# A change to a kernel

A Trainium2 kernel in raw Bass. Each change is traced through the code before it is run; then its result is given, and at the end why.

## The inputs

The reference program's inputs, by name, type and shape:

~~~text
L0_attn_x: float32 [16, 256, 256]
L0_attn_w_q: float32 [256, 256]
L0_attn_b_q: float32 [256]
L0_attn_w_k: float32 [256, 256]
L0_attn_b_k: float32 [256]
L0_attn_w_v: float32 [256, 256]
L0_attn_b_v: float32 [256]
L0_attn_w_g: float32 [256, 256]
L0_attn_b_g: float32 [256]
L0_attn_w_o: float32 [256, 256]
L0_attn_b_o: float32 [256]
L0_attn_gn_weight: float32 [256]
L0_attn_gn_bias: float32 [256]
L0_ffn_router_w: float32 [8, 256]
L0_ffn_gate_up_proj: float32 [8, 256, 1024]
L0_ffn_down_proj: float32 [8, 512, 256]
L0_ffn_shared_gate_w: float32 [256, 512]
L0_ffn_shared_up_w: float32 [256, 512]
L0_ffn_shared_down_w: float32 [512, 256]
~~~

## The kernel

This version passes the check below. Parts that the changes do not touch are left out, as marked.

~~~python
from contextlib import ExitStack
import numpy as np
import concourse.bass as bass
from concourse import mybir
F32 = mybir.dt.float32
F32R = mybir.dt.float32r
I32 = mybir.dt.int32
ALU = mybir.AluOpType
ACT = mybir.ActivationFunctionType
X = mybir.AxisListType.X
P = 128
SEQS, SEQ, D = 16, 256, 256
HEADS = 8
HD = D // HEADS
HALF = HD // 2
PAIRS = SEQS // 2
TOK = 2 * SEQ
TILES = TOK // P
NTILE = SEQS * SEQ // P
KT = D // P
EXPERTS, FF = 8, 512
FT = FF // P
SLOTS = NTILE + EXPERTS - 1
TOKENS = SEQS * SEQ
EARLY = NTILE - TILES - (EXPERTS - 1)
ROWS = 5
# ... lines 27 to 31 left out
HALF_FF = FF // 2
PARTED = {3: (0, 1), 4: (2, 3), 5: (4, 5), 6: (6, 7)}
SEATS = (EXPERTS - 1) * TOKENS + SLOTS * P
SEAT = 3
EPS = 1e-5
# ... lines 37 to 44 stand in the diff
            return nc.dram_tensor(name, shape, dt, kind="Internal").ap()
        def f32(ap):
            return ap.bitcast(F32)
        def tensors(stack):
            return lambda name, shape, dt=F32: stack.enter_context(nc.sbuf_tensor(name, shape, dt))
# ... lines 50 to 53 left out
        sb = tensors(ctx)
        ident = sb("ident", [P, P])
        causal = sb("causal", [P, P])
        before = sb("before", [P, P], F32R)
# ... lines 58 to 64 left out
        bias_g = sb("bias_g", [P, KT])
# ... lines 66 to 78 stand in the diff
        x1_last = sb("x1_last", [P, TILES, D])
# ... lines 80 to 98 left out
        logits = sb("logits", [P, TILES, EXPERTS])
        top = sb("top", [P, TILES])
        hot = sb("hot", [P, TILES, EXPERTS], F32R)
# ... lines 102 to 113 left out
        with ExitStack() as pairs:
            x1T = tensors(pairs)("x1T", [P, 2, KT, TOK], F32R)
# ... lines 116 to 118 left out
        with places:
            p_sb = tensors(places)
            wsgu = p_sb("wsgu", [P, 2, 2, KT, FF], F32R)
            x_res = p_sb("x_res", [P, TILES, D])
            dn_raw = p_sb("dn_raw", [P, FT * D])
# ... lines 124 to 137 stand in the diff
            v = p_sb("v", [P, TILES, D])
            sims = p_sb("sims", [P, 4, 2, 3, P])
            retT = p_sb("retT", [P, 2, TOK])
            hT_lo2 = p_sb("hT_lo2", [P, 2, TOK], F32R)
            y = p_sb("y", [P, TILES, D])
# ... lines 143 to 149 stand in the diff
        w_gu_hi = sb("w_gu_hi", [P, EXPERTS, KT, 2 * FF], F32R)
# ... lines 151 to 157 left out
        with ExitStack() as early:
            e_sb = tensors(early)
            e_rest = e_sb("e_rest", [P, 2 * TOK])
            raw_gu = e_sb("raw_gu", [P, 2, KT, FF])
        sb = tensors(ctx)
# ... lines 163 to 167 left out
        with ExitStack() as early:
            e_sb = tensors(early)
            with ExitStack() as raw:
# ... lines 171 to 177 stand in the diff
        ln2_e = sb("ln2_e", [P, 2])
# ... lines 179 to 186 left out
        ln_r = sb("ln_r", [P, TILES])
        nm = sb("nm", [P, TILES])
        nmr = sb("nmr", [P, TILES])
        duo = [ctx.enter_context(nc.psum_tensor(f"duo{i}", [P, 2, 512], F32)) for i in range(4)]
# ... lines 191 to 200 left out
        def gate_bank(t, k):
            if t == 0:
                return duo[3][:, k, :]
            return duo[2][:, 1, :] if t == 1 else duo[1][:, k, :]
        def x1_duo(f):
# ... lines 206 to 211 stand in the diff
            return ctx.enter_context(nc.semaphore(name))
        class sig:
# ... lines 214 to 217 left out
            c_in = new("c_in")
            r_in = new("r_in")
            wq_in = new("wq_in")
            wk_in = new("wk_in")
            wv_in = new("wv_in")
# ... lines 223 to 228 stand in the diff
            blank_ok = new("blank_ok")
# ... lines 230 to 235 left out
            prod_ok = new("prod_ok")
# ... lines 237 to 239 left out
            v_ok = new("v_ok")
# ... lines 241 to 260 left out
            z_ok = new("z_ok")
# ... lines 262 to 264 left out
            lnr_ok = new("lnr_ok")
# ... lines 266 to 271 left out
            x1T_lo = new("x1T_lo")
# ... lines 273 to 275 left out
            h_top = new("h_top")
# ... lines 277 to 286 stand in the diff
            zero_ok = new("zero_ok")
            zrow_out = new("zrow_out")
            free_out = new("free_out")
            route = new("route")
# ... lines 291 to 331 left out
        def at(value):
            return max(value, 0)
        def has(i):
            return 0 <= i < PAIRS
# ... lines 336 to 357 left out
        def over(ap, n):
            return bass.AP(ap.tensor, ap.offset, [list(ap.ap[0]), [0, n], *[list(a) for a in ap.ap[1:]]])
        def each(ap, n):
            return bass.AP(ap.tensor, ap.offset, [*[list(a) for a in ap.ap], [0, n]])
# ... lines 362 to 370 left out
        def _(sp):
# ... lines 372 to 386 left out
            sp.dma_start(x_in[:, :, :], x_t[1].rearrange("p (k n) -> p k n", k=KT)).then_inc(sig.xin, 16)
            sp.wait_ge(sig.rot_in[3], 16)
# ... lines 389 to 401 stand in the diff
            sp.dma_start(x1[:, 0, P:2 * P], squares[:, 3 * P:4 * P]).then_inc(sig.r_in, 16)
            sp.dma_start(priority[:, :], squares[:, 4 * P:4 * P + EXPERTS]).then_inc(sig.r_in, 16)
            sp.dma_start(slot_no[:, :], squares[:, 4 * P + EXPERTS:4 * P + EXPERTS + SLOTS]).then_inc(sig.r_in, 16)
            o = 4 * P + EXPERTS + SLOTS
            sp.dma_start(region[:, :], squares[:, o:o + EXPERTS]).then_inc(sig.r_in, 16)
            sp.dma_start(start[:, TILES, :], squares[:, o:o + EXPERTS]).then_inc(sig.r_in, 16)
            sp.dma_start(seats[:, :, :], token_seats.rearrange("p (t c) -> p t c", c=SEAT)).then_inc(sig.r_in, 16)
            sp.dma_start(seat_d, free_seats).then_inc(sig.free_out, 16)
            def gate_up_in(e):
                sp.dma_start(w_gu[:, e, :, :], gate_up[e].rearrange("(k p) n -> p k n", p=P))\
                    .then_inc(sig.egu_in[e], 16)
            gate_up_in(EXPERTS - 2)
            def step(t):
                if t and has(t + 1):
                    sp.wait_ge(sig.xT_lo, KT * (t + 1))
                    sp.dma_start(x_in[:, :, :], x_t[t + 1].rearrange("p (k n) -> p k n", k=KT)).then_inc(sig.xin, 16)
# ... lines 418 to 516 left out
        def _(act):
# ... lines 518 to 525 left out
            def x_hi(t):
                for k in range(KT):
# ... lines 528 to 531 left out
                    nc.scalar.activation(xT_of(t)[:, 0, k, :], x_in[:, k, :], ACT.Copy).then_inc(sig.xT_hi, 1)
            x_hi(0)
# ... lines 534 to 543 stand in the diff
                nc.scalar.activation(sims[:, j % 4, :, 1, :], sim_duo(a, j)[:, :, P:2 * P], ACT.Copy)\
# ... lines 545 to 554 left out
            def x1_hi(f):
# ... lines 556 to 562 stand in the diff
                    nc.scalar.activation(x1T[:, 0, k, :], x1T_duo(f)[:, k, :], ACT.Copy).then_inc(sig.x1T_hi, 1)
            def gate_act(t, parts=range(KT)):
                for k in parts:
                    act.wait_ge(sig.bias_g_in, 16)
                    act.wait_ge(sig.g_ps, KT * t + k + 1)
# ... lines 568 to 577 stand in the diff
                act.wait_ge(sig.h_rest, at(min(FT * f + j - 1, FT * (PAIRS - 2))))
# ... lines 579 to 606 left out
            def expert_hi(e):
# ... lines 608 to 619 left out
                nc.scalar.activation(w_gu_hi[:, e, :, :], w_gu[:, e, :, :], ACT.Copy).then_inc(sig.ew_hi, 1)
            def down_top(e):
                act.wait_ge(sig.dn_raw_in, 16 * (e + 1))
                if e:
                    act.wait_ge(sig.dn_top_out, 16 * e)
# ... lines 625 to 635 stand in the diff
            for t in range(1, PAIRS + 2):
# ... lines 637 to 658 left out
# ... lines 659 to 665 stand in the diff
# ... lines 666 to 680 left out
                if has(f):
# ... lines 682 to 696 left out
                    if t == PAIRS:
# ... lines 698 to 703 stand in the diff
# ... lines 704 to 706 left out
                    if t == 1:
                        act.wait_ge(sig.r_in, 16 * N_IN)
# ... lines 709 to 737 left out
            for part in range(2):
                cols = slice(HALF_FF * part, HALF_FF * (part + 1))
# ... lines 740 to 747 left out
        def _(pool):
# ... lines 749 to 754 stand in the diff
            def turn(t, g):
                pool.wait_ge(sig.swap_ok, 2 * t + g + 1)
# ... lines 757 to 762 stand in the diff
                    nc.gpsimd.tensor_tensor(xT_of(1)[:, 1, k, :], x_in[:, k, :], f32(xT_of(1)[:, 0, k, :]), ALU.subtract)\
                        .then_inc(sig.xT_lo, 1)
            def group_rstd(a):
                pool.wait_ge(sig.var_ok, 2 * a + 2)
                nc.gpsimd.tensor_scalar(var_e[:, :], var[:, :], EPS, None, ALU.add).then_inc(sig.eps_ok, 1)
# ... lines 768 to 823 left out
            def take_seats(p):
# ... lines 825 to 830 stand in the diff
# ... lines 831 to 857 left out
# ... lines 858 to 865 stand in the diff
                known = xz_d[0:TOKENS - TOK, :] if s < EARLY else xz_d
                pool.indirect_dma_start(xz[:, s % ROWS, :], None, known,
                                        bass.IndirectOffsetOnAxis(ap=seat[:, s, 0:1], axis=0))\
                    .then_inc(sig.xz_in[s % ROWS], 16)
# ... lines 870 to 904 left out
        def _(dve):
# ... lines 906 to 929 left out
            def masked(a, quad):
                for j in range(2 * quad, 2 * quad + 2):
                    dve.wait_ge(sig.s_off, 8 * a + j + 1)
                    dve.wait_ge(sig.av_ps, at(4 * a + j // 2 - 1))
# ... lines 934 to 944 stand in the diff
                    dve.wait_ge(sig.x1T_hi, KT * f + k + 1)
                    nc.vector.tensor_tensor(x1T[:, 1, k, :], x1T_duo(f)[:, k, :], f32(x1T[:, 0, k, :]), ALU.subtract)\
                        .then_inc(sig.x1T_lo, 1)
# ... lines 948 to 976 left out
            def shared_product(f, j):
# ... lines 978 to 980 left out
                to = s_act[:, j % 2, :] if h_parts(f) else hT[:, j, :]
# ... lines 982 to 988 left out
            def shared_sum(p, i):
                dve.wait_ge(sig.dn_ps, 2 * p + i + 1)
                dve.wait_ge(sig.x1_ok, TILES * (p + 1))
                dve.wait_ge(sig.zs_out, 16 * p)
                nc.vector.tensor_tensor(
                    zs[:, 2 * i:2 * i + 2, :], duo[2][:, i, :].rearrange("p (q n) -> p q n", q=2),
                    x1_of(p)[:, 2 * i:2 * i + 2, :], ALU.add)\
                    .then_inc(sig.zs_ok, 1)
# ... lines 997 to 1005 stand in the diff
                for q in tiles:
                    dve.wait_ge(sig.z_ok, 2 * p + q // 2 + 1)
                    nc.vector.bn_stats(stats[:, q, :], x_res[:, q, :]).then_inc(sig.st_ok, 1)
# ... lines 1009 to 1013 left out
            def expert_lo(e, n):
                dve.wait_ge(sig.ew_hi, n)
                nc.vector.tensor_tensor(w_gu[:, e, :, :].bitcast(F32R), w_gu[:, e, :, :], f32(w_gu_hi[:, e, :, :]),
                                        ALU.subtract).then_inc(sig.ew_lo, 1)
            def shared_weights_lo():
                dve.wait_ge(sig.w_hi, 5)
# ... lines 1020 to 1028 stand in the diff
                shared_product(f, 0)
# ... lines 1030 to 1083 left out
            def plan_late():
# ... lines 1085 to 1097 left out
                nc.vector.tensor_reduce(slot_r[:, EARLY:SLOTS], skipped[:, 0:late, :], X, ALU.add).then_inc(sig.plan, 1)
                dve.wait_ge(sig.plan, 28)
                nc.vector.tensor_copy(slot_ei[:, EARLY:SLOTS], slot_e[:, EARLY:SLOTS]).then_inc(sig.plan_ok, 1)
                nc.vector.tensor_tensor(slot_row[:, EARLY:SLOTS], slot_row[:, EARLY:SLOTS], slot_r[:, EARLY:SLOTS], ALU.add)\
                    .then_inc(sig.plan, 1)
# ... lines 1103 to 1118 stand in the diff
                    .then_inc(sig.route, 1)
                dve.wait_ge(sig.route, at(ROUTE * p + 4))
                nc.vector.tensor_reduce(first_of[:, :], ranked[:, :, :], X, ALU.max).then_inc(sig.route, 1)
                dve.wait_ge(sig.route, at(ROUTE * p + 5))
# ... lines 1123 to 1147 left out
            def rest_of_qk(side):
                dve.wait_ge(sig.w_hi, side + 1)
# ... lines 1150 to 1158 stand in the diff
# ... lines 1159 to 1163 left out
            nc.vector.tensor_reduce(mean_v[:, :, :], v_heads, X, ALU.add).then_inc(sig.center, 1)
            nc.vector.tensor_reduce(mean_b[:, :], b_heads, X, ALU.add).then_inc(sig.center, 1)
            dve.wait_ge(sig.center, 2)
            for k in range(KT):
# ... lines 1168 to 1178 stand in the diff
            products(0, 3)
            swap(0, 1)
            dve.wait_ge(sig.ident_in, 16 * 2)
            for t in range(1, PAIRS + 2):
# ... lines 1183 to 1204 left out
                if has(t):
# ... lines 1206 to 1214 stand in the diff
                    masked(t, 1)
# ... lines 1216 to 1264 left out
                if t == 1:
                    v_biased(t + 1)
# ... lines 1267 to 1276 stand in the diff
                        shared_sum(f, 1)
# ... lines 1278 to 1317 left out
            def last_act(part):
                cols = slice(HALF_FF * part, HALF_FF * (part + 1))
# ... lines 1320 to 1367 left out
        def _(pe):
            mm = nc.tensor.matmul
            def three(out_, left, right, kt, start=True, stop=True):
                for k in range(kt):
                    for n, (a, b) in enumerate(PASSES):
                        last = mm(out_, left(a, k), right(b, k), start=start and k == 0 and n == 0,
                                  stop=stop and k == kt - 1 and n == len(PASSES) - 1)
                return last
            def project(t, s):
                side, g = s % 2, s // 2
                if t == 0 and s == 0:
                    pe.wait_ge(sig.xin, 16)
                    pe.wait_ge(sig.wq_in, 16)
                    for k in range(KT):
                        last = mm(q_k_bank(t, s), raw_qk[:, 0, k, P * g:P * (g + 1)], x_in[:, k, :],
                                  start=k == 0, stop=k == KT - 1)
                    last.then_inc(sig.qk_ps, 1)
                    return
                if t == 0:
                    pe.wait_ge(sig.xT_hi, KT)
                    pe.wait_ge(sig.w_hi, side + 1)
                    for n, (a, b) in enumerate(PASSES):
                        if n == 1:
                            pe.wait_ge(sig.xT_lo, KT)
                        if n == 2:
                            pe.wait_ge(sig.w_lo, side + 1)
                        for k in range(KT):
                            last = mm(q_k_bank(t, s), wqk[:, side, a, k, P * g:P * (g + 1)], xT_of(t)[:, b, k, :],
                                      start=n + k == 0, stop=n == len(PASSES) - 1 and k == KT - 1)
                    last.then_inc(sig.qk_ps, 1)
                    return
                pe.wait_ge(sig.xT_lo, KT * (t + 1))
# ... lines 1400 to 1409 stand in the diff
                    pe.wait_ge(sig.prod_ok, 4 * t + s - 1)
                three(q_k_bank(t, s), lambda part, k: wqk[:, side, part, k, P * g:P * (g + 1)],
                      lambda part, k: xT_of(t)[:, part, k, :], KT).then_inc(sig.qk_ps, 1)
            def similarities(a, quad):
                b, g = quad % 2, quad // 2
                pe.wait_ge(sig.turned_ok, 2 * a + g + 1)
                if quad == 0:
# ... lines 1417 to 1422 stand in the diff
                for kb in range(2):
# ... lines 1424 to 1434 left out
            def values(a, n):
                b, g = n % 2, n // 2
                pe.wait_ge(sig.s_diag, 8 * a + 2 * n + 2)
                if b == 0:
# ... lines 1439 to 1444 stand in the diff
                for kb in range(2):
# ... lines 1446 to 1454 left out
            def first_v():
                def passes(q, chosen):
# ... lines 1457 to 1471 stand in the diff
                    first_v()
                    return
# ... lines 1474 to 1493 stand in the diff
                pe.wait_ge(sig.retT_ok, 2 * (a + 1))
                pe.wait_ge(sig.s_diag, 8 * (a + 1))
                if has(a + 1):
                    pe.wait_ge(sig.prod_ok, 4 * (a + 2))
# ... lines 1498 to 1502 left out
            def x1_transposes(f):
# ... lines 1504 to 1523 left out
                else:
                    for k in range(KT):
# ... lines 1526 to 1543 stand in the diff
                                pe.wait_ge(sig.v_ok, 2 * (f + 3))
# ... lines 1545 to 1550 left out
                    else:
# ... lines 1552 to 1563 stand in the diff
                    pe.wait_ge(sig.counts_ok, 2)
                w = TILES * EXPERTS
                flat = hot[:, :, :].rearrange("p t e -> p (t e)")
                mm(x1_duo(f)[:, 1, 2 * w:3 * w], before[:, :], flat, start=True, stop=True)
                mm(x1_duo(f)[:, 1, 3 * w:4 * w], ones[:, :], flat, start=True, stop=True).then_inc(sig.rank_ps, 1)
            def y_transposes(a):
                pe.wait_ge(sig.rn_ok, 2 * (a + 1))
                for k in range(KT):
                    for q in range(TILES):
                        last = nc.tensor.transpose(duo[3][:, k, q * P:(q + 1) * P], y[:, q, k * P:(k + 1) * P], ident[:, :])
# ... lines 1574 to 1581 stand in the diff
                        last = nc.tensor.transpose(duo[3][:, 0, k * P:(k + 1) * P], xz[:, s % ROWS, k * P:(k + 1) * P], ident[:, :])
                    last.then_inc(sig.xsT_ps, 1)
            def shared_down(f, half):
# ... lines 1585 to 1596 left out
                if half == 0:
                    if f == PAIRS - 1:
# ... lines 1599 to 1604 stand in the diff
# ... lines 1605 to 1614 left out
            def output(a):
                pe.wait_ge(sig.c_in, 16 * 4)
                pe.wait_ge(sig.yT_ok, KT * (a + 1))
# ... lines 1618 to 1634 stand in the diff
# ... lines 1635 to 1637 left out
# ... lines 1638 to 1645 stand in the diff
                a, f = t - 1, t - 2
                if has(a):
                    for n in range(4):
                        if t != 2:
# ... lines 1650 to 1655 stand in the diff
# ... lines 1656 to 1666 left out
                if t == 1:
                    gate_project(t, [0])
                    for n in range(4):
                        similarities(t, n)
                        if n == 0:
                            gate_project(t, [1])
                        else:
# ... lines 1674 to 1686 stand in the diff
# ... lines 1687 to 1711 left out
            halves = (ehT, ehT_lo)
# ... lines 1713 to 1803 left out
def tables():
# ... lines 1805 to 1812 left out
    rotation = np.zeros((4, 2, HALF, 2, 2, 2, SEQ))
# ... lines 1814 to 1820 left out
    squares = np.zeros((P, 4 * P + EXPERTS + SLOTS + EXPERTS), f)
# ... lines 1822 to 1828 left out
    token_seats = np.zeros((P, NTILE, SEAT), np.int32)
    token_seats[:, :, 0:2] = (np.arange(NTILE)[None, :] * P + r[:, None])[:, :, None]
    free_seats = np.zeros((SEATS, SEAT), np.int32)
    free_seats[:, 0] = TOKENS
    spare = np.arange(SEATS)
    spare = 2 * np.minimum(spare // TOKENS, EXPERTS - 1) * P + spare % (2 * P)
# ... lines 1835 to 1840 left out
def kernel(**inputs):
# ... lines 1842 to 1845 left out
    def give(name, a):
        arrays[name] = a
        args.append(nc.dram_tensor(name, a.shape, mybir.dt.from_np(a.dtype), kind="ExternalInput").ap())
    for name in _INS:
# ... lines 1850 to 1854 left out
        if name in ("L0_attn_b_g", "L0_attn_gn_weight", "L0_attn_gn_bias"):
            a = np.ascontiguousarray(a.reshape(KT, P).T).reshape(D)
        if name == "L0_ffn_router_w":
            a = np.ascontiguousarray(a.reshape(EXPERTS, KT, P).transpose(2, 1, 0)).reshape(P, KT * EXPERTS)
# ... lines 1859 to 1864 stand in the diff
# ... lines 1865 to 1867 left out
~~~

## The check

Each version is built for the chip and then run in the instruction-level simulator with its race detector on. The run must end, and the outputs must be finite and agree with the reference within bounds. A version can fail by a data race, a semaphore race, a deadlock, NaN or inf, wrong values, a read of memory that it has not written, or a refusal by the build. The simulator fills memory that was never written with NaN and refuses most reads of bytes that still belong to an earlier tile.

## Change 1, to the kernel above

~~~diff
--- before.py
+++ after.py
@@ -37,8 +37,9 @@
 N_IN = 8
 ROUTE = 13
 PASSES = ((0, 0), (0, 1), (1, 0))
+DR = D + EXPERTS
 def build(nc, x, w_q, b_q, w_k, b_k, w_v, b_v, w_g, b_g, w_o, b_o, gn_w, gn_b, router_w,
-          gate_up, down, sh_gate, sh_up, sh_down, x_t, rotation, squares, token_seats, free_seats, out):
+          gate_up, down, sh_gate, sh_up, sh_down, x_t, w_o_t, b_o_col, rotation, squares, token_seats, free_seats, out):
     ctx = ExitStack()
     with ctx:
         def scratch(name, shape, dt=F32):
@@ -66,13 +67,16 @@
         bias_o = sb("bias_o", [P, D])
         norm_w = sb("norm_w", [P, KT])
         norm_b = sb("norm_b", [P, KT])
-        wr = sb("wr", [P, KT, 2, EXPERTS], F32R)
         raw_r = sb("raw_r", [P, KT, EXPERTS])
+        minus_part = sb("minus_part", [P, 1])
+        xr = sb("xr", [P, 3, TILES, EXPERTS])
+        top_raw = sb("top_raw", [P, TILES])
         mean_v = sb("mean_v", [P, KT, HEADS])
         mean_b = sb("mean_b", [P, HEADS])
         with ExitStack() as outputs:
-            wo = tensors(outputs)("wo", [P, KT, D])
+            wo = tensors(outputs)("wo", [P, KT, DR])
         ehT_lo = sb("ehT_lo", [P, FT, P], F32R)
+        past_wo = sb("past_wo", [P, KT * EXPERTS])
         wsd = sb("wsd", [P, FT, D])
         with ExitStack() as gates:
             gateT = tensors(gates)("gateT", [P, 2, KT, TOK])
@@ -124,14 +128,20 @@
             dn_top = p_sb("dn_top", [P, FT * D], F32R)
             dn_low = p_sb("dn_low", [P, FT * D], F32R)
             wqk = p_sb("wqk", [P, 2, 2, KT, D], F32R)
-            wvg = p_sb("wvg", [P, 2, KT, 2 * D], F32R)
+            wv = p_sb("wv", [P, 2, KT, DR], F32R)
+            wg_hi = p_sb("wg_hi", [P, KT, D], F32R)
+            past_wg = p_sb("past_wg", [P, KT * D - 2 * KT * EXPERTS])
             turned = p_sb("turned", [P, 2, 2, TOK])
             cross = p_sb("cross", [P, 2, 2, TOK])
             swapped = p_sb("swapped", [P, 2, 2, TOK])
             rot = p_sb("rot", [P, 8, SEQ])
             early_gu = p_sb("early_gu", [P, KT * 2 * FF])
-            wo_s = p_sb("wo_s", [P, 2, KT, D], F32R)
-            yT_hi = p_sb("yT_hi", [P, KT, TOK], F32R)
+            wo_s = p_sb("wo_s", [P, 2, KT, DR], F32R)
+            wg_lo = p_sb("wg_lo", [P, KT, D], F32R)
+            minus_mean = p_sb("minus_mean", [P, EXPERTS])
+            bo_col = p_sb("bo_col", [P, EXPERTS])
+            c_bc = p_sb("c_bc", [P, EXPERTS])
+            past_wo_s = p_sb("past_wo_s", [P, KT * D - (2 * KT + 3) * EXPERTS])
             xT = p_sb("xT", [P, 2, KT, TOK], F32R)
             x_in = p_sb("x_in", [P, KT, TOK])
             hT_lo1 = p_sb("hT_lo1", [P, 2, TOK], F32R)
@@ -143,7 +153,7 @@
             yT = p_sb("yT", [P, KT, TOK])
             early_hi = p_sb("early_hi", [P, KT * 2 * FF])
             yT_lo = p_sb("yT_lo", [P, KT, TOK], F32R)
-            spare = p_sb("spare", [P, 2 * TOK])
+            yT_hi = p_sb("yT_hi", [P, KT, TOK], F32R)
         sb = tensors(ctx)
         w_dn = sb("w_dn", [P, EXPERTS, FT, D], F32R)
         w_gu = sb("w_gu", [P, EXPERTS, KT, 2 * FF])
@@ -171,7 +181,7 @@
                 raw_qk = tensors(raw)("raw_qk", [P, 2, KT, D])
                 raw_vg = tensors(raw)("raw_vg", [P, KT, 2 * D])
             wsd_s = e_sb("wsd_s", [P, 2, FT, D], F32R)
-            lgT = e_sb("lgT", [2 * EXPERTS, TOK])
+            wo_t = e_sb("wo_t", [P, KT, D])
         xz = sb("xz", [P, ROWS, 2 * D])
         st2 = sb("st2", [P, 2, 6])
         mv2 = sb("mv2", [P, 2, 2])
@@ -206,6 +216,15 @@
             return duo[3] if f == PAIRS - 1 else duo[2]
         def x1T_duo(f):
             return duo[0] if f == PAIRS - 2 else x1_duo(f)
+        def v_bank(q):
+            return duo[1 - q // 2][:, q % 2, :]
+        def out_duo(a, i):
+            if a == 0:
+                return (duo[3], duo[1])[i]
+            return (duo[2], duo[3])[i] if a == PAIRS - 1 else (duo[0], duo[3])[i]
+        small = duo[0][:, 1, 3 * P:4 * P]
+        mean_ps, c_ps = small[:, 0:EXPERTS], small[:, EXPERTS:2 * EXPERTS]
+        wor_ps = duo[2][:, 1, 0:KT * EXPERTS].rearrange("p (k e) -> p k e", k=KT)
         def xT_of(t):
             return x1T if t == 1 else xT
         def new(name):
@@ -223,6 +242,17 @@
             wg_in = new("wg_in")
             warm_ok = new("warm_ok")
             raw_in = new("raw_in")
+            wr_in = new("wr_in")
+            wot_in = new("wot_in")
+            mean_ps = new("mean_ps")
+            mean_ok = new("mean_ok")
+            wr_ok = new("wr_ok")
+            wr_hi = new("wr_hi")
+            wr_lo = new("wr_lo")
+            c_ps = new("c_ps")
+            c_ok = new("c_ok")
+            wor_ps = new("wor_ps")
+            wor_ok = new("wor_ok")
             w_hi = new("w_hi")
             w_lo = new("w_lo")
             center = new("center")
@@ -277,10 +307,6 @@
             h_rest = new("h_rest")
             wsd_hi = new("wsd_hi")
             wsd_lo = new("wsd_lo")
-            lgT_ps = new("lgT_ps")
-            lgT_ok = new("lgT_ok")
-            lg_ps = new("lg_ps")
-            lg_ok = new("lg_ok")
             dn_ps = new("dn_ps")
             zs_ok = new("zs_ok")
             zs_out = new("zs_out")
@@ -389,13 +415,13 @@
             sp.wait_ge(sig.wg_in, 16)
             sp.dma_start(raw_gu[:, 0, :, :], sh_gate.rearrange("(k p) n -> p k n", p=P)).then_inc(sig.raw_in, 16)
             sp.dma_start(raw_gu[:, 1, :, :], sh_up.rearrange("(k p) n -> p k n", p=P)).then_inc(sig.raw_in, 16)
-            sp.dma_start(raw_r[:, :, :], router_w.rearrange("p (k e) -> p k e", k=KT)).then_inc(sig.raw_in, 16)
             sp.dma_start(ident[:, :], squares[:, 0:P]).then_inc(sig.ident_in, 16)
             sp.dma_start(causal[:, :], squares[:, P:2 * P]).then_inc(sig.ident_in, 16)
-            sp.dma_start(wo[:, :, :], w_o.rearrange("(k p) n -> p k n", p=P)).then_inc(sig.c_in, 16)
+            sp.dma_start(wo_t[:, :, :], w_o_t.rearrange("(k p) n -> p k n", p=P)).then_inc(sig.wot_in, 16)
             sp.dma_start(bias_o[:, :], spread(b_o)).then_inc(sig.c_in, 16)
             sp.dma_start(norm_w[:, :], gn_w.rearrange("(p k) -> p k", k=KT)).then_inc(sig.c_in, 16)
             sp.dma_start(norm_b[:, :], gn_b.rearrange("(p k) -> p k", k=KT)).then_inc(sig.c_in, 16)
+            sp.dma_start(wo[:, :, 0:D], w_o.rearrange("(k p) n -> p k n", p=P)).then_inc(sig.c_in, 16)
             sp.dma_start(x_res[:, :, :], tile_rows(x, 0, TILES)).then_inc(sig.xres_in, 16)
             sp.dma_start(wsd[:, :, :], sh_down.rearrange("(k p) n -> p k n", p=P)).then_inc(sig.r_in, 16)
             sp.dma_start(x1[:, 0, 0:P], squares[:, 2 * P:3 * P]).then_inc(sig.r_in, 16)
@@ -534,10 +560,16 @@
             for side, landed_ in enumerate((sig.wq_in, sig.wk_in)):
                 act.wait_ge(landed_, 16)
                 nc.scalar.activation(wqk[:, side, 0, :, :], raw_qk[:, side, :, :], ACT.Copy).then_inc(sig.w_hi, 1)
+            act.wait_ge(sig.mean_ps, 1)
+            nc.scalar.activation(minus_mean[:, :], mean_ps, ACT.Copy).then_inc(sig.mean_ok, 1)
+            act.wait_ge(sig.wr_ok, 1)
+            nc.scalar.activation(wv[:, 0, :, D:DR], raw_r[:, :, :], ACT.Copy).then_inc(sig.wr_hi, 1)
             act.wait_ge(sig.center, 4)
-            nc.scalar.activation(wvg[:, 0, :, 0:D], raw_vg[:, :, 0:D], ACT.Copy).then_inc(sig.w_hi, 1)
+            nc.scalar.activation(wv[:, 0, :, 0:D], raw_vg[:, :, 0:D], ACT.Copy).then_inc(sig.w_hi, 1)
             act.wait_ge(sig.wg_in, 16)
-            nc.scalar.activation(wvg[:, 0, :, D:2 * D], raw_vg[:, :, D:2 * D], ACT.Copy).then_inc(sig.w_hi, 1)
+            nc.scalar.activation(wg_hi[:, :, :], raw_vg[:, :, D:2 * D], ACT.Copy).then_inc(sig.w_hi, 1)
+            act.wait_ge(sig.c_ps, 1)
+            nc.scalar.activation(c_bc[:, :], c_ps, ACT.Copy).then_inc(sig.c_ok, 1)
             def off_diagonal(a, j):
                 act.wait_ge(sig.s_ps, 8 * a + j + 1)
                 act.wait_ge(sig.av_ps, at(4 * a + j // 2 - 1))
@@ -556,7 +588,6 @@
                 for k in range(KT):
                     act.wait_ge(sig.x1T_ps, KT * f + k + 1)
                     act.wait_ge(sig.gu_ps, 2 * FT * f)
-                    act.wait_ge(sig.lgT_ps, f)
                     if f == 0:
                         act.wait_ge(sig.g_ps, KT * 2)
                         act.wait_ge(sig.qk_ps, 4 * 2)
@@ -568,10 +599,6 @@
                     act.wait_ge(sig.yT_ok, at(KT * (t - 1)))
                     nc.scalar.activation(gateT[:, t % 2, k, :], gate_bank(t, k), ACT.Silu, bias=bias_g[:, k:k + 1])\
                         .then_inc(sig.gate_ok, 1)
-            def logits_copy(f):
-                act.wait_ge(sig.lgT_ps, f + 1)
-                act.wait_ge(sig.lg_ps, f)
-                nc.scalar.activation(lgT[:, :], x1_duo(f)[0:2 * EXPERTS, 0, :], ACT.Copy).then_inc(sig.lgT_ok, 1)
             def shared_act(f, j):
                 act.wait_ge(sig.gu_ps, 2 * FT * f + 2 * j + 1)
                 act.wait_ge(sig.h_ok, at(FT * f + j - 1))
@@ -625,11 +652,13 @@
                     act.wait_ge(sig.dn_low_ok, e)
                 nc.scalar.activation(dn_top[:, :], dn_raw[:, :], ACT.Copy).then_inc(sig.dn_top_ok, 1)
             def later_weights_hi():
-                act.wait_ge(sig.raw_in, 16 * 3)
+                act.wait_ge(sig.wor_ps, 1)
+                nc.scalar.activation(wo[:, :, D:DR], wor_ps, ACT.Copy).then_inc(sig.wor_ok, 1)
+                act.wait_ge(sig.raw_in, 16 * 2)
                 nc.scalar.activation(wsgu[:, :, 0, :, :], raw_gu[:, :, :, :], ACT.Copy).then_inc(sig.w_hi, 1)
-                nc.scalar.activation(wr[:, :, 0, :], raw_r[:, :, :], ACT.Copy).then_inc(sig.w_hi, 1)
+            def output_weights_hi():
                 act.wait_ge(sig.c_in, 16 * 4)
-                act.wait_ge(sig.w_lo, 4)
+                act.wait_ge(sig.wor_ok, 1)
                 nc.scalar.activation(wo_s[:, 0, :, :], wo[:, :, :], ACT.Copy).then_inc(sig.w_hi, 1)
             x_hi(1)
             gate_act(0)
@@ -659,7 +688,6 @@
                 if has(t):
                     gate_act(t, [0] if t == 1 else range(KT))
                 if has(f):
-                    logits_copy(f)
                     if t == PAIRS:
                         expert_hi(1)
                     if t == PAIRS + 1:
@@ -698,6 +726,8 @@
                         expert_hi(4)
                 if has(a) and t < PAIRS:
                     y_scaled(a)
+                    if t == 1:
+                        output_weights_hi()
                     if in_parts(a):
                         y_top(a)
                     if t == 3:
@@ -749,6 +779,9 @@
             nc.gpsimd.memset(minus_half[:, :], -0.5).then_inc(sig.zero_ok, 1)
             nc.gpsimd.memset(minus_one[:, :], -1.0).then_inc(sig.zero_ok, 1)
             nc.gpsimd.memset(inv_e[:, :], float(np.exp(-1.0))).then_inc(sig.zero_ok, 1)
+            nc.gpsimd.memset(minus_part[:, :], -1.0 / D).then_inc(sig.zero_ok, 1)
+            pool.dma_start(raw_r[:, :, :], router_w.rearrange("p (k e) -> p k e", k=KT)).then_inc(sig.wr_in, 16)
+            pool.dma_start(bo_col[:, 0:KT], b_o_col.rearrange("(p k) -> p k", k=KT)).then_inc(sig.wr_in, 16)
             pool.wait_ge(sig.blank_ok, 1)
             pool.dma_start(xz_d[TOKENS:TOKENS + 1, :], y[0:1, 0:2, :].rearrange("p q d -> p (q d)"))\
                 .then_inc(sig.zrow_out, 16)
@@ -757,6 +790,13 @@
                 pool.wait_ge(sig.prod_ok, 4 * t + 2 * g + 2)
                 nc.gpsimd.tensor_tensor(turned[:, g, :, :], turned[:, g, :, :], swapped[:, g, :, :], ALU.add)\
                     .then_inc(sig.turned_ok, 1)
+            def router_weights():
+                pool.wait_ge(sig.mean_ok, 1)
+                nc.gpsimd.tensor_tensor(raw_r[:, :, :], raw_r[:, :, :], over(minus_mean[:, :], KT), ALU.add)\
+                    .then_inc(sig.wr_ok, 1)
+                pool.wait_ge(sig.wr_hi, 1)
+                nc.gpsimd.tensor_tensor(wv[:, 1, :, D:DR], raw_r[:, :, :], f32(wv[:, 0, :, D:DR]), ALU.subtract)\
+                    .then_inc(sig.wr_lo, 1)
             def second_x_lo():
                 for k in range(KT):
                     pool.wait_ge(sig.xT_hi, KT + k + 1)
@@ -825,6 +865,7 @@
                 seat_scores(p)
                 for q in range(TILES):
                     seat_scatter(p, q)
+            router_weights()
             for t in range(PAIRS + 2):
                 a, f = t - 1, t - 2
                 if has(f) and t <= PAIRS:
@@ -858,8 +899,6 @@
             def gather(s):
                 if s >= ROWS:
                     pool.wait_ge(sig.sum_ok, s - ROWS + 1)
-                if s == ROWS - 1:
-                    pool.wait_ge(sig.lg_ps, PAIRS)
                 if s == EARLY:
                     pool.wait_ge(sig.zs_out, 16 * PAIRS)
                 seat_wait(pool, s)
@@ -934,11 +973,15 @@
                     src = sim_duo(a, j)[:, :, :].rearrange("p h (b q) -> p h b q", q=P)[:, :, 0:3:2, :]
                     mask = bass.AP(causal[:, :].tensor, 0, [[P, P], [0, 2], [0, 2], [1, P]])
                     nc.vector.tensor_tensor(sims[:, j % 4, :, 0::2, :], src, mask, ALU.mult).then_inc(sig.s_diag, 1)
-            def v_biased(t):
-                for i in range(2):
+            def v_biased(t, halves=range(2)):
+                for i in halves:
                     dve.wait_ge(sig.v_ps, 2 * t + i + 1)
+                    if t == 0:
+                        dve.wait_ge(sig.c_ok, 1)
+                    nc.vector.tensor_tensor(xr[:, t % 3, 2 * i:2 * i + 2, :], duo[1 - i][:, :, D:DR],
+                                            over(c_bc[:, :], 2), ALU.add)
                     dve.wait_ge(sig.av_ps, 4 * t)
-                    nc.vector.tensor_tensor(v[:, 2 * i:2 * i + 2, :], duo[0][:, i, :].rearrange("p (q n) -> p q n", q=2),
+                    nc.vector.tensor_tensor(v[:, 2 * i:2 * i + 2, :], duo[1 - i][:, :, 0:D],
                                             over(bias_v[:, :], 2), ALU.add).then_inc(sig.v_ok, 1)
             def x1_lo(f):
                 for k in range(KT):
@@ -997,9 +1040,12 @@
             def output_sum(a, halves=range(2)):
                 for i in halves:
                     dve.wait_ge(sig.o_ps, 2 * a + i + 1)
+                    dve.wait_ge(sig.v_ok, 2 * (a + 1))
+                    nc.vector.tensor_tensor(logits[:, 2 * i:2 * i + 2, :], out_duo(a, i)[:, :, D:DR],
+                                            xr[:, a % 3, 2 * i:2 * i + 2, :], ALU.add)
                     dve.wait_ge(sig.xb_ok, a + 1)
                     nc.vector.tensor_tensor(
-                        x_res[:, 2 * i:2 * i + 2, :], duo[3][:, i, :].rearrange("p (q n) -> p q n", q=2),
+                        x_res[:, 2 * i:2 * i + 2, :], out_duo(a, i)[:, :, 0:D],
                         x_res[:, 2 * i:2 * i + 2, :], ALU.add)\
                         .then_inc(sig.z_ok, 1)
             def statistics(p, tiles=range(TILES)):
@@ -1020,9 +1066,7 @@
                 nc.vector.tensor_tensor(wsgu[:, :, 1, :, :], raw_gu[:, :, :, :], f32(wsgu[:, :, 0, :, :]), ALU.subtract)\
                     .then_inc(sig.w_lo, 1)
             def later_weights_lo():
-                dve.wait_ge(sig.w_hi, 7)
-                nc.vector.tensor_tensor(wr[:, :, 1, :], raw_r[:, :, :], f32(wr[:, :, 0, :]), ALU.subtract)\
-                    .then_inc(sig.w_lo, 1)
+                dve.wait_ge(sig.w_hi, 6)
                 nc.vector.tensor_tensor(wo_s[:, 1, :, :], wo[:, :, :], f32(wo_s[:, 0, :, :]), ALU.subtract)\
                     .then_inc(sig.w_lo, 1)
             def last_products(f):
@@ -1103,16 +1147,14 @@
                 dve.wait_ge(sig.plan, 29)
                 nc.vector.tensor_copy(slot_ri[:, EARLY:SLOTS], slot_row[:, EARLY:SLOTS]).then_inc(sig.plan_ok, 1)
             def choose(p):
-                dve.wait_ge(sig.lg_ps, p + 1)
+                dve.wait_ge(sig.z_ok, 2 * (p + 1))
                 dve.wait_ge(sig.r_in, 16 * N_IN)
-                parts = x1_duo(p)[:, 1, 0:2 * TILES * EXPERTS].rearrange("p (q h e) -> p q h e", h=2, e=EXPERTS)
-                nc.vector.tensor_reduce(logits[:, :, :], parts.rearrange("p q h e -> p q e h"), X, ALU.add)\
-                    .then_inc(sig.route, 1)
+                nc.vector.tensor_reduce(top_raw[:, :], logits[:, :, :], X, ALU.max).then_inc(sig.route, 1)
                 dve.wait_ge(sig.route, at(ROUTE * p + 1))
+                dve.wait_ge(sig.lnr_ok, p + 1)
                 dve.wait_ge(sig.pow_ok, at(p))
-                nc.vector.tensor_reduce(top[:, :], logits[:, :, :], X, ALU.max).then_inc(sig.route, 1)
-                dve.wait_ge(sig.route, at(ROUTE * p + 2))
-                nc.vector.tensor_tensor(hot[:, :, :], logits[:, :, :], each(top[:, :], EXPERTS), ALU.is_equal)\
+                nc.vector.tensor_tensor(top[:, :], top_raw[:, :], ln_r[:, :], ALU.mult).then_inc(sig.route, 1)
+                nc.vector.tensor_tensor(hot[:, :, :], logits[:, :, :], each(top_raw[:, :], EXPERTS), ALU.is_equal)\
                     .then_inc(sig.route, 1)
                 dve.wait_ge(sig.route, at(ROUTE * p + 3))
                 nc.vector.tensor_tensor(ranked[:, :, :], f32(hot[:, :, :]), over(priority[:, :], TILES), ALU.mult)\
@@ -1150,9 +1192,13 @@
                 nc.vector.tensor_tensor(wqk[:, side, 1, :, :], raw_qk[:, side, :, :], f32(wqk[:, side, 0, :, :]),
                                         ALU.subtract).then_inc(sig.w_lo, 1)
             rest_of_qk(0)
-            def rest_of_vg(n, cols):
-                dve.wait_ge(sig.w_hi, n)
-                nc.vector.tensor_tensor(wvg[:, 1, :, cols], raw_vg[:, :, cols], f32(wvg[:, 0, :, cols]), ALU.subtract)\
+            def rest_of_v():
+                dve.wait_ge(sig.w_hi, 3)
+                nc.vector.tensor_tensor(wv[:, 1, :, 0:D], raw_vg[:, :, 0:D], f32(wv[:, 0, :, 0:D]), ALU.subtract)\
+                    .then_inc(sig.w_lo, 1)
+            def rest_of_g():
+                dve.wait_ge(sig.w_hi, 4)
+                nc.vector.tensor_tensor(wg_lo[:, :, :], raw_vg[:, :, D:2 * D], f32(wg_hi[:, :, :]), ALU.subtract)\
                     .then_inc(sig.w_lo, 1)
             dve.wait_ge(sig.first_in, 16 * 2)
             products(0, 0)
@@ -1168,11 +1214,11 @@
                 nc.vector.scalar_tensor_tensor(out=v_heads[:, k], in0=each(mean_v[:, k, :], HD), scalar=-1.0 / HD,
                                                in1=v_heads[:, k], op0=ALU.mult, op1=ALU.add).then_inc(sig.center, 1)
             products(0, 1)
-            rest_of_vg(3, slice(0, D))
+            rest_of_v()
             nc.vector.scalar_tensor_tensor(out=b_heads, in0=each(mean_b[:, :], HD), scalar=-1.0 / HD,
                                            in1=b_heads, op0=ALU.mult, op1=ALU.add).then_inc(sig.center, 1)
             swap(0, 0)
-            rest_of_vg(4, slice(D, 2 * D))
+            rest_of_g()
             products(0, 2)
             dve.wait_ge(sig.center, 5)
             v_biased(0)
@@ -1206,9 +1252,11 @@
                     products(t, 2)
                     products(t, 3)
                     swap(t, 0)
+                    if t != 2:
+                        v_biased(t, [0])
                     swap(t, 1)
                     if t != 2:
-                        v_biased(t)
+                        v_biased(t, [1])
                 if t == 1:
                     variance(a)
                     masked(t, 0)
@@ -1267,10 +1315,10 @@
                     later_weights_lo()
                 if in_parts(a):
                     y_rest(a)
+                if has(f):
+                    shared_sum(f, 0)
                     if t == 3:
                         expert_lo(EXPERTS - 2, 1)
-                if has(f):
-                    shared_sum(f, 0)
                     if t == PAIRS:
                         x1_lo(a)
                     if t <= PAIRS:
@@ -1400,10 +1448,10 @@
                 if t == 2:
                     pe.wait_ge(sig.retT_ok, 2 * t)
                     if s > 1:
-                        pe.wait_ge(sig.z_ok, s - 1)
+                        pe.wait_ge(sig.z_ok, 1)
                 elif s < 2:
                     pe.wait_ge(sig.prod_ok, 4 * (t - 1) + 2)
-                    pe.wait_ge(sig.z_ok, at(2 * (t - 2) + s + 1))
+                    pe.wait_ge(sig.z_ok, at(2 * (t - 2) + 2))
                     if t == 1:
                         pe.wait_ge(sig.gate_ok, s + 1)
                 else:
@@ -1417,6 +1465,7 @@
                     pe.wait_ge(sig.v_ok, 2 * (a + 1))
                     if a > 1:
                         pe.wait_ge(sig.gate_ok, KT * (a + 1))
+                        pe.wait_ge(sig.z_ok, 2 * (a - 1) + 1)
                     pe.wait_ge(sig.h_ok, at(FT * (a - 1)))
                 if quad == 1 and a == PAIRS - 1:
                     pe.wait_ge(sig.z_ok, 2 * a)
@@ -1439,6 +1488,8 @@
                     pe.wait_ge(sig.zs_ok, at(2 * (a - 2) + g + 1))
                     if a == 0:
                         pe.wait_ge(sig.prod_ok, 4)
+                        if g:
+                            pe.wait_ge(sig.wor_ok, 1)
                     if a == 1:
                         pe.wait_ge(sig.retT_ok, 2)
                         pe.wait_ge(sig.gate_ok, KT * 2)
@@ -1457,15 +1508,19 @@
                     for n in chosen:
                         a, b = PASSES[n]
                         for k in range(KT):
-                            last = mm(duo[0][:, q // 2, D * (q % 2):D * (q % 2 + 1)], xT[:, a, k, q * P:(q + 1) * P],
-                                      wvg[:, b, k, 0:D], start=n + k == 0, stop=n == 1 and k == KT - 1)
+                            last = mm(v_bank(q)[:, 0:DR], xT[:, a, k, q * P:(q + 1) * P],
+                                      wv[:, b, k, :], start=n + k == 0, stop=n == 1 and k == KT - 1)
                     return last
                 pe.wait_ge(sig.w_hi, 3)
+                pe.wait_ge(sig.wr_hi, 1)
                 passes(0, (0, 2))
                 passes(2, (0, 2))
                 pe.wait_ge(sig.w_lo, 3)
+                pe.wait_ge(sig.wr_lo, 1)
                 for q in range(0, TILES, 2):
                     passes(q, (1,))
+                    if q + 1 == TILES - 1:
+                        pe.wait_ge(sig.c_ok, 1)
                     passes(q + 1, (0, 2, 1)).then_inc(sig.v_ps, 1)
             def v_project(t):
                 if t == 0:
@@ -1474,20 +1529,24 @@
                 pe.wait_ge(sig.xT_lo, KT * (t + 1))
                 pe.wait_ge(sig.s_diag, 8 * t)
                 for q in range(TILES):
-                    last = three(duo[0][:, q // 2, D * (q % 2):D * (q % 2 + 1)],
+                    last = three(v_bank(q)[:, 0:DR],
                                  lambda part, k: xT_of(t)[:, part, k, q * P:(q + 1) * P],
-                                 lambda part, k: wvg[:, part, k, 0:D], KT)
+                                 lambda part, k: wv[:, part, k, :], KT)
                     if q % 2:
                         last.then_inc(sig.v_ps, 1)
             def gate_project(t, parts=range(KT)):
                 if t == 0:
                     pe.wait_ge(sig.w_lo, 4)
                     pe.wait_ge(sig.prod_ok, 2)
+                if t > 1:
+                    pe.wait_ge(sig.v_ok, 2 * t + 1)
+                if t == 2:
+                    pe.wait_ge(sig.z_ok, 2)
                 for n in parts:
                     if t == 1:
                         pe.wait_ge(sig.retT_ok, 2)
                         pe.wait_ge(sig.gate_ok, KT + n)
-                    three(gate_bank(t, n), lambda part, k: wvg[:, part, k, D + P * n:D + P * (n + 1)],
+                    three(gate_bank(t, n), lambda part, k: (wg_hi, wg_lo)[part][:, k, P * n:P * (n + 1)],
                           lambda part, k: xT_of(t)[:, part, k, :], KT).then_inc(sig.g_ps, 1)
             def ret_transposes(a):
                 pe.wait_ge(sig.ident_in, 16 * 2)
@@ -1526,18 +1585,31 @@
                         for q in range(TILES):
                             last = turn_tile(k, q)
                         last.then_inc(sig.x1T_ps, 1)
-            def router(f):
-                pe.wait_ge(sig.x1T_lo, KT * (f + 1))
-                if f == 0:
-                    pe.wait_ge(sig.w_lo, 6)
-                    pe.wait_ge(sig.r_in, 16 * N_IN)
+            def column_means():
+                pe.wait_ge(sig.zero_ok, 4)
+                pe.wait_ge(sig.wr_in, 16 * 2)
                 for k in range(KT):
-                    for part in range(2):
-                        last = mm(x1_duo(f)[0:2 * EXPERTS, 0, :], wr[:, k, :, :].rearrange("p h e -> p (h e)"),
-                                  x1T[:, part, k, :], start=k + part == 0, stop=k + part == KT)
-                last.then_inc(sig.lgT_ps, 1)
+                    last = mm(mean_ps, each(minus_part[:, 0:1], P)[:, 0, :], raw_r[:, k, :], start=k == 0, stop=k == KT - 1)
+                last.then_inc(sig.mean_ps, 1)
+            def router_of_bias():
+                pe.wait_ge(sig.wr_ok, 1)
+                for k in range(KT):
+                    last = mm(c_ps, each(bo_col[:, k:k + 1], P)[:, 0, :], raw_r[:, k, :], start=k == 0, stop=k == KT - 1)
+                last.then_inc(sig.c_ps, 1)
+            def router_of_output():
+                pe.wait_ge(sig.wot_in, 16)
+                pe.wait_ge(sig.prod_ok, 4)
+                for n in range(KT):
+                    for k in range(KT):
+                        last = mm(wor_ps[:, n, :], wo_t[:, k, n * P:(n + 1) * P], raw_r[:, k, :],
+                                  start=k == 0, stop=k == KT - 1)
+                last.then_inc(sig.wor_ps, 1)
             def gate_up_shared(f, j, i):
                 if i == 0:
+                    if j == 0:
+                        pe.wait_ge(sig.x1T_lo, KT * (f + 1))
+                        if f == 0:
+                            pe.wait_ge(sig.w_lo, 5)
                     if j < 2:
                         if has(f + 2):
                             if j == 0:
@@ -1552,12 +1624,6 @@
                         pe.wait_ge(sig.h_ok, FT * f + j - 1)
                 three(duo[j % 2][:, i, :], lambda part, k: wsgu[:, i, part, k, j * P:(j + 1) * P],
                       lambda part, k: x1T[:, part, k, :], KT).then_inc(sig.gu_ps, 1)
-            def logits_transposes(f):
-                pe.wait_ge(sig.lgT_ok, f + 1)
-                for q in range(TILES):
-                    last = nc.tensor.transpose(x1_duo(f)[:, 1, 2 * q * EXPERTS:2 * (q + 1) * EXPERTS],
-                                               lgT[:, q * P:(q + 1) * P], ident[0:2 * EXPERTS, 0:2 * EXPERTS])
-                last.then_inc(sig.lg_ps, 1)
             def rank(f):
                 pe.wait_ge(sig.hot_ok, f + 1)
                 if f == 0:
@@ -1574,8 +1640,6 @@
                 last.then_inc(sig.yT_ps, 1)
             def slot_transposes(s):
                 if is_slot(s):
-                    if s == 0:
-                        pe.wait_ge(sig.lgT_ok, PAIRS)
                     rows_wait(pe, s)
                     pe.wait_ge(sig.xsT_lo, at(s))
                     for k in range(KT):
@@ -1599,6 +1663,8 @@
                         pe.wait_ge(sig.zs_ok, 2 * f)
                     else:
                         pe.wait_ge(sig.route, ROUTE * f + 11)
+                    if f == PAIRS - 2:
+                        pe.wait_ge(sig.z_ok, 2 * (PAIRS - 1) + 1)
                     if f == 0:
                         pe.wait_ge(sig.wsd_lo, 1)
                     pe.wait_ge(sig.h_rest if h_parts(f) else sig.h_ok, FT * (f + 1) - 1)
@@ -1618,17 +1684,23 @@
                 if in_parts(a):
                     pe.wait_ge(sig.yT_rest, KT * a)
                     if a == 1:
-                        pe.wait_ge(sig.w_lo, 7)
+                        pe.wait_ge(sig.w_lo, 6)
+                if a == 0:
+                    pe.wait_ge(sig.wor_ok, 1)
+                if a == PAIRS - 1:
+                    pe.wait_ge(sig.route, ROUTE * (a - 1) + 11)
                 for q in range(TILES):
+                    to = out_duo(a, q // 2)[:, q % 2, 0:DR]
+                    if a == 0 and q == 2:
+                        pe.wait_ge(sig.v_ok, 2 * 2 + 1)
                     if in_parts(a):
                         halves = (yT_hi, yT_lo)
-                        last = three(duo[3][:, q // 2, D * (q % 2):D * (q % 2 + 1)],
+                        last = three(to,
                                      lambda part, k: halves[part][:, k, q * P:(q + 1) * P],
                                      lambda part, k: wo_s[:, part, k, :], KT)
                     else:
                         for k in range(KT):
-                            last = mm(duo[3][:, q // 2, D * (q % 2):D * (q % 2 + 1)], yT[:, k, q * P:(q + 1) * P],
-                                      wo[:, k, :], start=(k == 0), stop=(k == KT - 1))
+                            last = mm(to, yT[:, k, q * P:(q + 1) * P], wo[:, k, :], start=(k == 0), stop=(k == KT - 1))
                     if q % 2:
                         last.then_inc(sig.o_ps, 1)
             def expert_of(s):
@@ -1638,8 +1710,12 @@
             blank = y[:, 0:2, :].rearrange("p q d -> p (q d)")
             for n in range(BLANKS):
                 mm(duo[0][:, 0, 0:D], blank[:, 0:P], blank[:, 0:D], start=True, stop=True)
-            for s in (0, 2, 1, 3):
-                project(0, s)
+            project(0, 0)
+            project(0, 2)
+            column_means()
+            project(0, 1)
+            project(0, 3)
+            router_of_bias()
             v_project(0)
             gate_project(0)
             for t in range(1, PAIRS + 2):
@@ -1650,6 +1726,8 @@
                             similarities(a, n)
                             if n:
                                 values(a, n - 1)
+                        if t == 1 and n == 0:
+                            router_of_output()
                         if has(t):
                             project(t, n)
                     if t != 2:
@@ -1674,13 +1752,8 @@
                             values(t, n - 1)
                     values(t, 3)
                 if has(f):
-                    router(f)
                     gate_up_shared(f, 0, 0)
-                    if t == PAIRS + 1:
-                        logits_transposes(f)
                     gate_up_shared(f, 0, 1)
-                    if t <= PAIRS:
-                        logits_transposes(f)
                     gate_up_shared(f, 1, 0)
                     gate_up_shared(f, 1, 1)
                     gate_up_shared(f, 2, 0)
@@ -1859,6 +1932,8 @@
         give(name, a.reshape(SEQS * SEQ, D) if name == "L0_attn_x" else a)
     x_t = np.asarray(inputs["L0_attn_x"]).reshape(PAIRS, TOK, KT, P).transpose(0, 3, 2, 1)
     give("x_t", np.ascontiguousarray(x_t).reshape(PAIRS, P, KT * TOK))
+    give("w_o_t", np.ascontiguousarray(np.asarray(inputs["L0_attn_w_o"]).T))
+    give("b_o_col", np.ascontiguousarray(np.asarray(inputs["L0_attn_b_o"]).reshape(KT, P).T).reshape(D))
     for name, table in zip(("rotation", "squares", "token_seats", "free_seats"), tables()):
         give(name, table)
     args.append(nc.dram_tensor("out_rows", (TOKENS + 2 * EXPERTS * P, D), F32, kind="ExternalOutput").ap())
~~~

### Trace

1. The hunks, in order.
- Constants: `DR = D + EXPERTS` = 264; `build` gains `w_o_t`, `b_o_col`.
- SBUF: `wr` and `lgT` go; `minus_part`, `xr`, `top_raw`, `wo_t` come; `wo` and `wo_s` widen to DR; `wvg` splits into `wv`, `wg_hi`, `wg_lo`; `yT_hi` takes `spare`'s place.
- PSUM helpers: `v_bank`, `out_duo`, `small` in `duo[0]` bank 1, `wor_ps` in `duo[2]` bank 1.
- Semaphores: eleven new, four `lg*` gone.
- SP: `raw_in` has two loads; `wo_t` added; `wo` filled in `0:D`.
- ACT: copies of the mean, router columns, `c_bc`, `wor_ps`; `output_weights_hi` split off; `logits_copy` gone.
- Pool: `minus_part`, two loads, `router_weights`; a `lg_ps` wait gone.
- DVE: `v_biased` writes `xr`, `output_sum` writes `logits`, `choose` scales by `ln_r`; `w_hi`/`w_lo` counts shift.
- PE: `column_means`, `router_of_bias`, `router_of_output`; `router` and `logits_transposes` gone; new bank waits.
- Host: two arrays.

2. Layout, in elements per partition. `wvg` was 2·2·512 = 2048; now 1056 + 512 + 480 = 2048. `wo_s` + `yT_hi` was 1024 + 1024; now 1056 + 512 + 24 + 456 = 2048. `spare` was 1024, as is `yT_hi`. `wo` = 528 = `ehT_lo` 512 + `past_wo` 16. `wo_t` = 512, as `lgT` was. Later offsets hold; permanent growth is only some 280 bytes.

3. Aliases. The bytes from `wqk` on are 2048 per `w_gu` expert, so `wo_s`, `wg_lo` and `c_bc` lie under `w_gu[:, 7]`, and `yT_lo`, `yT_hi` under `w_gu_hi[:, 7]`. Does expert 7's load still come late enough? `wg_lo` is last read by `gate_project(7)` and `c_bc` by `v_biased(7)`, both in t = 7. The load's wait is left out. If it follows output(6), as the extent of `wo_s` use suggests, both are probably earlier. This remains open.

4. Does `wo_t` share bytes with raw weights? `raw_qk` + `raw_vg` = 2048 elements and `wsd_s` = 2048, so `wo_t` lies past both, under `xz[:, 4]`. The removed `pool.wait_ge(sig.lg_ps, PAIRS)` guarded it. The gather now needs seats from routing, which needs `wo[:, :, D:DR]`, hence `wor_ps`, so the order survives by dependence.

5. Arithmetic. `column_means` multiplies -1/256 by `raw_r` over two k: minus the column mean on every partition. Pool adds it, so (z - mean)·W = z·W_centred. `wo_t[p,k,n]` = w_o[n, 128k+p], so `wor_ps[:, n, :]` is rows 128n.. of w_o·W, copied to `wo[:, n, D:DR]`. `c_ps` is b_o·W. `logits` = x·W + c + y·(w_o·W); a positive `ln_r` leaves the argmax alone, and `top` gets the scale. Whether an unseen reader wants all scaled logits cannot be read; `pow_ok` guards `top`, which is scaled. Host argument order matches `build`.

6. Start-up cycle? ACT waits `mean_ps`; PE sends it after `project(0, 2)`, whose `w_hi` 1, `w_lo` 1 and `xT_lo` come from work ahead of that ACT wait or independent of it. Pool's `router_weights` waits `mean_ok`, then `wr_hi`; ACT waits `wr_ok` between them. `router_of_bias` waits `wr_ok`; ACT waits `c_ps` after its w_hi 4. No edge returns. `zero_ok` ≥ 4 counts four printed memsets, `minus_part` last.

7. Bank `duo[0][:, 1]`: `small` is columns 384-399, and v for q = 3 takes 0-263. The Trainium skill's PSUM page says a start flag clears written-bits over the bank, not data, and that two engines must not share it at once. ACT's read of `c_ps` is closed by `if q + 1 == TILES - 1: pe.wait_ge(sig.c_ok, 1)`; ACT's read of `mean_ps` precedes `c_ps` through `wr_ok`.

8. Does first v in `duo[1]` meet q/k results? `gate_project(0)` waits `prod_ok` 2 for `duo[3]`, and `values(0)` waits `prod_ok` 4 for `duo[2]`. That places q/k in those two, leaving `duo[1]` free. `q_k_bank` itself is left out.

9. `wor_ps` waits `prod_ok` 4 and is read by ACT. `values(0, 2)` waits `wor_ok`, and output(0) too. ACT's call of `later_weights_hi` is left out; were it behind work needing `values(0, 3)`, it would deadlock. PE issues `router_of_output` after `similarities(0, 0)`, early; no visible line shows a cycle.

10. Counts. `w_hi`: q, k, v, g, shared = 5, `wo_s` = 6. `w_lo`: 2, v 3, g 4, shared 5, `wo_s` 6. Waits 3, 4, 5, 6 agree. `raw_in` 32 = two loads; `c_in` stays four. `choose` keeps routes 1, 2, 3 (`top_raw`, `top`, `hot`); `hot` reads `top_raw` after the route 1 wait.

11. v halves: i = 0 reads `duo[1]` (q 0, 1), i = 1 `duo[0]`. `gate_project(t)` for t > 1 enters `duo[1]` after `v_ok` 2t+1, which DVE gives before `swap(t, 1)`; PE needs no later swap first. For t = 2, output(0) half 1 is in `duo[1]`: it waits `v_ok` 5, and the gate waits `z_ok` 2.

12. Middle outputs, say a = 3: q 0, 1 in `duo[0]`, q 2, 3 in `duo[3]`. Is `duo[0]` free of v(4)? `output` waits only `yT_ok`, which descends from `rn_ok`; DVE's printed order at t = 1 puts `variance` after `v_biased`. The next writer, `similarities(4, 0)`, waits `z_ok` 2·3+1 = 7. Project(5) waits `z_ok` 8. The order against `gate_up_shared` in `duo[0]` is partly left out.

13. Last trips. output(7) writes `duo[2]` after route 13·6+11 = 89, so rank(6) has been read; `shared_down(6)` then waits `z_ok` 15. That needs output(7) earlier in PE order. DVE's `x1_lo(7)` directly after `shared_sum(6, 0)` agrees with it.

14. `logits` is now single-buffered from `output_sum` to `choose`. Could `output_sum(f+1)` overwrite f's? `shared_down(f)` waits route 13f+11 before `shared_sum(f, 0)`, and route 89 stands before output(7); both put `choose(f)` early in the iteration. The exact call is left out. `xr` has three slots; `v_biased(2)` precedes `output_sum(0)`, which three cover. Its write is fenced by the following `v_ok`, VectorE being strict FIFO.

15. Removed waits: `x1_hi`'s `lgT_ps` is covered by `gu_ps` 8f, and slot 0's `lgT_ok` by `x1T_lo` 16 taken in `gate_up_shared(7, 0, 0)`. That same wait covers rank's bank.

16. Legality: Pool touches only SBUF, each DVE add has one PSUM input, and 264 columns fit a 512-column bank. Zero-step stationary operands step within a partition only.

17. No fault is met in printed lines. The riskiest new access is output in `duo[0]`, closed onward by `pe.wait_ge(sig.z_ok, 2 * (a - 1) + 1)`; the remaining doubt is unseen order around expert 7's bytes and `logits`. The forecast is a pass, with a data race as the next likeliest outcome.

Verdict before the run: it passes the check (chance of passing: 72 in 100).

### Result

The version passed the check. It also gave the right result on a Trainium2 chip.

## Why change 1 passed

A near version failed with a data race:

~~~text
PsumBankConflict: PSUM bank conflict (core 0): PE WRITE(duo0) and the earlier Activation READ(duo0) both use PSUM bank 1, partitions 0-31, and nothing orders them: the earlier instruction is Activation instruction #14 and engine PE is only synchronized with Activation instructions through #12.
Prior Instruction I-1465 : ACT Activation wait:S[c_ps]>=1 out=[dt.float32@c_bc_set:[[8, 128], [1, 8]]] in=[dt.float32@duo0_set+904:[[1024, 128], [1, 8]], 0, 1, 0] func=ActivationFunctionType.Copy  update:S[c_ok]++1
[cut]
~~~

From that version to this one (the hunks that bear on the fault; 9 others are left out):

~~~diff
--- before.py
+++ after.py
@@ -1521,4 +1520,6 @@
                 for q in range(0, TILES, 2):
                     passes(q, (1,))
+                    if q + 1 == TILES - 1:
+                        pe.wait_ge(sig.c_ok, 1)
                     passes(q + 1, (0, 2, 1)).then_inc(sig.v_ps, 1)
             def v_project(t):
~~~

The tightest new place is bank 1 of `duo[0]`. `c_ps` takes columns 392 to 399 there, and v for q = 3 takes columns 0 to 263 of the same bank, since `v_bank(3)` is `duo[0][:, 1, :]`. The columns do not overlap. The rule is in the message and on the Trainium skill's PSUM page: two engines must not touch one bank on the same partitions at the same time, at whatever columns.

ACT reads `c_ps` into `c_bc` as its last copy of that group: the `wv` copy (third on `w_hi`), the `wg_hi` copy, then `c_bc`. Without the `c_ok` wait, PE has by q = 3 waited on no ACT signal later than `w_hi` 3, so it knows ACT just through the `wv` copy. The near version lacked `pe.wait_ge(sig.c_ok, 1)` under `if q + 1 == TILES - 1:`.

Its message fits. The ACT read is at `duo0_set+904` = 512 + 392, which is `c_ps`. It is instruction #14, while PE is synchronized through #12, two copies earlier. The PE write is not named beyond `duo0` bank 1; it is likely the q = 3 passes. With the `c_ok` wait, those passes start after the read has completed.

The near version's behaviour on a chip is not shown. This version's correct chip result was reported separately.

The trace in hindsight. The forecast was right. Step 7 decided it: it put v for q = 3 in the bank of `small` and closed the ACT read with the `c_ok` wait, the line whose absence failed in the near version.

False in step 12: "`output` waits only `yT_ok`". It first waits `c_in` 64, and `yT_rest` 6 as well if `in_parts(3)` holds. False in step 7: `small` is columns 384 to 511; only the part that `mean_ps` and `c_ps` use is 384 to 399, so the conclusion stands. Off in step 2: the permanent growth of some 280 bytes leaves out `past_wo`; with its 64 bytes the printed tensors grow by 340 bytes per partition.

Steps 3, 8, 9, 12 and 14 leaned on left-out lines: expert 7's load, `q_k_bank`, the call of `later_weights_hi`, part of the order in `duo[0]`, and the call of `choose`. The pass shows no fault from these in the simulator, and the chip gave the right result; neither shows which unseen line orders them. Step 17 named another access as riskiest.

To carry over. When a small matmul result is parked in unused columns of a PSUM bank, check that the next PE write to that bank waits for the completion of the other engine's read, even where the columns are disjoint.
